# A change to a kernel

A Trainium2 kernel in raw Bass. Each change is traced through the code before it is run; then its result is given, and at the end why.

## The inputs

From the reference program:

~~~python
kernel_name = 'mk_conv_seq_d2_conv_nchw1024_r4_e644af'
~~~

The reference program's inputs, by name, type and shape:

~~~text
x: float32 [4, 256, 16, 16]
L0_conv_w1: float32 [64, 256, 1, 1]
L0_conv_gn1_scale: float32 [64]
L0_conv_gn1_bias: float32 [64]
L0_conv_w_off: float32 [27, 64, 3, 3]
L0_conv_b_off: float32 [27]
L0_conv_w2: float32 [64, 64, 3, 3]
L0_conv_gn2_scale: float32 [64]
L0_conv_gn2_bias: float32 [64]
L0_conv_w3: float32 [256, 64, 1, 1]
L0_conv_gn3_scale: float32 [256]
L0_conv_gn3_bias: float32 [256]
L1_conv_w1: float32 [64, 256, 1, 1]
L1_conv_peg_w: float32 [64, 1, 3, 3]
L1_conv_peg_b: float32 [64]
L1_conv_w2: float32 [64, 64, 3, 3]
L1_conv_w3: float32 [256, 64, 1, 1]
L1_conv_bn1_g: float32 [64]
L1_conv_bn1_b: float32 [64]
L1_conv_bn1_m: float32 [64]
L1_conv_bn1_v: float32 [64]
L1_conv_bn2_g: float32 [64]
L1_conv_bn2_b: float32 [64]
L1_conv_bn2_m: float32 [64]
L1_conv_bn2_v: float32 [64]
L1_conv_bn3_g: float32 [256]
L1_conv_bn3_b: float32 [256]
L1_conv_bn3_m: float32 [256]
L1_conv_bn3_v: float32 [256]
~~~

## The kernel

This version passes the check below.

~~~python
from contextlib import ExitStack
import concourse.bass as bass
from concourse import mybir
P = 128
B, C, H, W = 4, 256, 16, 16
HALVES = 2
B2 = B // HALVES
N = H * W
CB = 64
TAPS = 9
OFF = 3 * TAPS
OFF_ROWS = 32
CH = C // P
PIX = B2 * N
NQ = N // P
T = B2 * NQ
ROWS_Q = H // NQ
PER_SLOT = 3
SLOT_OF = (1, 2, 0)
TURNS = TAPS // PER_SLOT
TAPS_A = 5
BANK = 512
V_MAIN = BANK // CB
UNITS = T * HALVES
ROOT_AT, NORMALISE_AT = 20, 22
WHOLE = UNITS - HALVES
THIRDS = tuple((i, j) for i in range(WHOLE) for j in range(TURNS)) + tuple(
    (WHOLE + h, j) for j in range(TURNS) for h in range(HALVES))
def third_after(t, k):
    return THIRDS.index((HALVES * t + 1, k // PER_SLOT)) + 1
def products_before(i, j):
    return i + 1 if i < WHOLE else WHOLE + HALVES * j + i - WHOLE + 1
HP, WP = H + 2, W + 2
EPS = 1e-5
QMAX = float(2 ** 15 - 1)
LEAST_MAX = 1e-12
ROUND = 1.5 * 2.0 ** 23
QUOTS = 3
SQRT2 = 1.4142135623730951
LEAST_POWER = 2.0 ** -14
F32 = mybir.dt.float32
BF16 = mybir.dt.bfloat16
I32 = mybir.dt.int32
U8 = mybir.dt.uint8
I8 = mybir.dt.int8
ALU = mybir.AluOpType
ACT = mybir.ActivationFunctionType
AX_X = mybir.AxisListType.X
(V_GN1S, V_GN1B, V_GN2S, V_GN2B, V_GN3S, V_GN3B, V_PEGB, V_BOFF, V_BNG, V_BNB, V_BNM, V_BNV) = (
    0, 1, 2, 3, 4, 8, 12, 13, 14, 18, 22, 26)
V_COLS = 30
Q_W1, Q_PEG, Q_W2, Q_W3 = 0, CH * CB, CH * CB + TAPS, CH * CB + TAPS + TAPS * CB
Q_COLS = Q_W3 + C
C_FOLD, C_COORD, C_ID, C_AVG8, C_DEV8 = 0, CB, CB + H, CB + H + P, CB + H + 2 * P
C_COLS = C_DEV8 + P
PIECES = ((0, 0, 0, 1), (0, 0, 1, 1), (1, 0, 0, 2), (0, 1, 0, 2), (1, 1, 0, 2))
IDLE = (7, 2, 3, 4, 8, 5, 1, 7, 7, 5, 0, 6, 0, 6, 0, 2, 0, 3)
def build(nc, x, first, pairs, consts, woff, grid, w2, w3, wq, out):
    with ExitStack() as ctx:
        def sb(name, shape, dt=F32):
            return ctx.enter_context(nc.sbuf_tensor(name, shape, dt))
        def ps(name, shape):
            return ctx.enter_context(nc.psum_tensor(name, shape, F32))
        def sem(name):
            return ctx.enter_context(nc.semaphore(name))
        x_sb = sb("x_sb", [P, CH, B2, HALVES, N])
        first_sb = sb("first_sb", [P, CH * CB + V_COLS])
        w1_sb = first_sb[:, 0:CH * CB].rearrange("p (c o) -> p c o", c=CH)
        vec = first_sb[:, CH * CB:CH * CB + V_COLS]
        consts_sb = sb("consts_sb", [P, C_COLS])
        pairs_sb = sb("pairs_sb", [P, 2 * P])
        avg2, dev2 = pairs_sb[:, 0:P], pairs_sb[:, P:2 * P]
        ident = consts_sb[:, C_ID:C_ID + P]
        avg8 = consts_sb[:, C_AVG8:C_AVG8 + P]
        dev8 = consts_sb[:, C_DEV8:C_DEV8 + P]
        fold = consts_sb[:, C_FOLD:C_FOLD + CB]
        coord = consts_sb[:, C_COORD:C_COORD + H]
        woff_sb = sb("woff_sb", [P, TAPS, CB])
        grid_sb = sb("grid_sb", [CB, PIX])
        w2_sb = sb("w2_sb", [P, TAPS * CB])
        w3_sb = sb("w3_sb", [P, HALVES, C])
        wq_sb = sb("wq_sb", [P, Q_COLS])
        wq_mag = sb("wq_mag", [P, Q_COLS])
        wq_sign = sb("wq_sign", [P, Q_COLS])
        wqb = sb("wqb", [P, Q_COLS], BF16)
        w1q = sb("w1q", [P, CH * CB])
        w3q = sb("w3q", [P, C])
        pegq = sb("pegq", [P, TAPS, CB], BF16)
        feat = sb("feat", [P, B2, HP, WP])
        feat_flat = sb("feat_flat", [P, PIX])
        om_sb = sb("om_sb", [P, PIX])
        omt_sb = sb("omt_sb", [P, B2, NQ, HALVES, OFF_ROWS])
        mask = sb("mask", [P, B2, NQ, HALVES, TAPS])
        hats = sb("hats", [P, T, HALVES, 2, TAPS, H])
        g_rows = [sb(f"g_rows{i}", [P, TAPS, H, W]) for i in range(3)]
        g_cols = [[sb(f"g_cols{t}{h}", [P, TAPS * NQ, P]) for h in range(HALVES)] for t in range(T)]
        v_sb = sb("v_sb", [P, B, NQ, TAPS, CB])
        feat2 = sb("feat2", [P, B2, N])
        spent = [g_cols[0][h][:].rearrange("p k n -> p (k n)") for h in range(HALVES)]
        SIZE = CH * PIX * HALVES
        def pieces(t):
            return t.rearrange("p (c b h n) -> p c b h n", c=CH, b=B2, h=HALVES)
        y0 = pieces(spent[0][:, 0:SIZE])
        act = sb("act", [P, B2, N])
        quot, res = (pieces(g_cols[1][h][:].rearrange("p k n -> p (k n)")[:, 0:SIZE]) for h in range(HALVES))
        pads = [sb(f"pad{i}", [P, B2, HALVES, HP, WP], BF16) for i in range(2)]
        raw = sb("raw", [P, B2, N])
        zeros = sb("zeros", [P, P], BF16)
        zero_sb = sb("zero_sb", [P, 1])
        one_sb = sb("one_sb", [P, 1])
        minus_round = sb("minus_round", [P, 1])
        plus_round = sb("plus_round", [P, 1])
        eps_sb = sb("eps_sb", [P, 1])
        stats = sb("stats", [P, B2, 4, 6])
        mv = sb("mv", [P, B2, 4, 2])
        var = sb("var", [P, B2, 4])
        dev_sb = sb("dev_sb", [P, B2, 4])
        std = sb("std", [P, B2, 4])
        rstd = sb("rstd", [P, B2, 4])
        gn_scale = sb("gn_scale", [P, B2, 4])
        mean_gamma = sb("mean_gamma", [P, B2, 4])
        gn_bias = sb("gn_bias", [P, B2, 4])
        bn_std = sb("bn_std", [P, 4])
        bn_inv = sb("bn_inv", [P, 4])
        bn_off = sb("bn_off", [P, 4])
        piece_max = sb("piece_max", [P, B2, 4])
        mx = sb("mx", [P, 5, B2])
        unused = sb("unused", [P, B2 * P])
        least_scale = sb("least_scale", [P, 1])
        first_max = sb("first_max", [P, 5])
        first_scale = sb("first_scale", [P, 5])
        q_inv = sb("q_inv", [P, 5])
        q_scale = sb("q_scale", [P, 5])
        q_floor = sb("q_floor", [P, 1])
        bn_minus = sb("bn_minus", [P, 2])
        bn_mul = sb("bn_mul", [P, 4])
        slot = [ps(f"slot{i}", [P, 2 * BANK]) for i in range(3)]
        both_acc = ps("acc", [P, B2 * BANK])
        acc = [both_acc[:, BANK * b2:BANK * b2 + BANK] for b2 in range(B2)]
        small = [slot[2][:, BANK * b2:BANK * b2 + BANK] for b2 in range(B2)]
        first_in, pairs_in, consts_in, woff_in, grid_in, w2_in, w3_in, wq_in, stored = (
            sem(n) for n in ("first_in", "pairs_in", "consts_in", "woff_in", "grid_in", "w2_in", "w3_in", "wq_in", "stored"))
        x_in = [[sem(f"x_in{b2}{c}") for c in range(CH)] for b2 in range(B2)]
        zeros_ready = sem("zeros_ready")
        pads_zero = sem("pads_zero")
        bn_var_ready = sem("bn_var_ready")
        bn_std_ready = sem("bn_std_ready")
        conv1_done = sem("conv1_done")
        mv_ready = sem("mv_ready")
        sums_done = sem("sums_done")
        sq_ready = sem("sq_ready")
        sq_done = sem("sq_done")
        mean_done = sem("mean_done")
        var_ready = sem("var_ready")
        std_ready = sem("std_ready")
        gn_ready = sem("gn_ready")
        feat_ready = sem("feat_ready")
        flat_ready = sem("flat_ready")
        om_done = sem("om_done")
        om_ready = sem("om_ready")
        om_rest_ready = sem("om_rest_ready")
        omt_done = sem("omt_done")
        omt_ready = sem("omt_ready")
        mask_ready = sem("mask_ready")
        diff_ready = sem("diff_ready")
        abs_ready = sem("abs_ready")
        hats_made = sem("hats_made")
        relu1_ready = sem("relu1_ready")
        hats_ready = sem("hats_ready")
        v_done = sem("v_done")
        v_ready = sem("v_ready")
        g_ready = sem("g_ready")
        turned = sem("turned")
        g_copied = sem("g_copied")
        sampled = sem("sampled")
        feat2_ready = sem("feat2_ready")
        conv3_done = sem("conv3_done")
        norm3_ready = sem("norm3_ready")
        half_read = sem("half_read")
        sign_ready = sem("sign_ready")
        wq_ready = sem("wq_ready")
        placed = sem("placed")
        max_ready = sem("max_ready")
        max_spread = sem("max_spread")
        relu_ready = sem("relu_ready")
        quot_ready = sem("quot_ready")
        quot_by_act = sem("quot_by_act")
        inv_ready = sem("inv_ready")
        whole_by_act = sem("whole_by_act")
        whole_by_dve = sem("whole_by_dve")
        lo_ready = sem("lo_ready")
        hi_ready = sem("hi_ready")
        qconv_done = sem("qconv_done")
        raw_ready = sem("raw_ready")
        act_ready = sem("act_ready")
        sum_ready = sem("sum_ready")
        half_ready = sem("half_ready")
        res_ready = sem("res_ready")
        chain = sem("dve_chain")
        block = ctx.enter_context(nc.Block())
        def window(tile, b2, k):
            dy, dx = k // 3, k % 3
            return tile[:, b2, dy:dy + H, dx:dx + W]
        def inner(tile, b2):
            return tile[:, b2, 1:1 + H, 1:1 + W]
        def image(t):
            return t.rearrange("p (y x) -> p y x", y=H)
        def conv3_out(c, h, b2):
            if b2 == 1 and c == 0:
                return acc[h][:, 0:N]
            bank = c * (1 - b2)
            return slot[h][:, BANK * bank:BANK * bank + N]
        def vars_of(b2):
            return small[0][:, 16:20] if b2 == 0 else slot[1][:, BANK:BANK + 4]
        def sums_of(n, b2):
            return acc[0][:, N:N + 8] if n == 3 else small[b2][:, 0:8]
        SPREADS = (0, 1, 3, 4, 5)
        def spread_of(n, b2):
            return small[0][:, P + P * b2:2 * P + P * b2]
        def last_out(c, b2):
            return ((slot[0], slot[1]), (both_acc, slot[2]))[b2][c][:].rearrange("p (h n) -> p h n", h=HALVES)[:, :, 0:N]
        def rows(h):
            return slice(CB * h, CB * h + CB)
        def flat(t):
            return t.rearrange("p h n -> p (h n)")
        x_v = x.rearrange("(h b) (c p) n -> b c p h n", h=HALVES, c=CH)
        out_v = out.rearrange("(h b) (c p) n -> b c p h n", h=HALVES, c=CH)
        @block.sync
        def _(sp):
            sp.dma_start(first_sb[:], first).then_inc(first_in, 16)
            sp.dma_start(x_sb[:, 1, 0], x_v[0, 1]).then_inc(x_in[0][1], 16)
            sp.dma_start(pairs_sb[:], pairs).then_inc(pairs_in, 16)
            for c in range(CH):
                sp.dma_start(x_sb[:, c, 1], x_v[1, c]).then_inc(x_in[1][c], 16)
            sp.dma_start(woff_sb[:], woff).then_inc(woff_in, 16)
            sp.dma_start(grid_sb[:], grid).then_inc(grid_in, 16)
            sp.dma_start(consts_sb[:], consts).then_inc(consts_in, 16)
            sp.dma_start(w2_sb[:], w2).then_inc(w2_in, 16)
            sp.dma_start(wq_sb[:], wq).then_inc(wq_in, 16)
            sp.dma_start(w3_sb[:], w3).then_inc(w3_in, 16)
            for i, (c, b2, h, n) in enumerate(PIECES):
                sp.wait_ge(res_ready, i + 1)
                if i == len(PIECES) - 1:
                    sp.wait_ge(half_ready, 1)
                sp.dma_start(out_v[b2, c, :, h:h + n], res[:, c, b2, h:h + n]).then_inc(stored, 16)
            sp.wait_ge(stored, 16 * len(PIECES))
        @block.gpsimd
        def _(pool):
            nc.gpsimd.memset(feat[:], 0.0).then_inc(pads_zero, 1)
            for t in pads:
                nc.gpsimd.memset(t[:], 0.0).then_inc(pads_zero, 1)
            for b2 in range(B2):
                pool.wait_ge(feat_ready, b2 + 1)
                nc.gpsimd.tensor_copy(image(feat_flat[:, N * b2:N * b2 + N]), inner(feat, b2)).then_inc(flat_ready, 1)
            pool.wait_ge(wq_ready, 1)
            nc.gpsimd.tensor_tensor(
                pegq[:], fold.unsqueeze(1).to_broadcast([P, TAPS, CB]),
                wqb[:, Q_PEG:Q_PEG + TAPS].unsqueeze(2).to_broadcast([P, TAPS, CB]), ALU.mult).then_inc(placed, 1)
        @block.tensor
        def _(pe):
            def idle(n, bank):
                for _ in range(n):
                    nc.tensor.matmul(bank.rearrange("p (r n) -> p r n", n=P), zeros[:],
                                     zeros[:].unsqueeze(1).to_broadcast([P, BANK // P, P]), start=True, stop=True)
            spare = slot[1][:, BANK:2 * BANK]
            pe.wait_ge(zeros_ready, 1)
            idle(IDLE[0], spare)
            def conv1(b2):
                for c in range(CH):
                    pe.wait_ge(x_in[b2][c], 16)
                    for h in range(HALVES):
                        mm = nc.tensor.matmul(acc[b2][rows(h), 0:N], w1_sb[:, c, :], x_sb[:, c, b2, h, :],
                                              start=(c == 0), stop=(c == CH - 1))
                mm.then_inc(conv1_done, 1)
            def pair_sums(n, b2):
                pe.wait_ge(mv_ready, n)
                nc.tensor.matmul(sums_of(n, b2)[:, 0:2], avg2, mv[:, b2, 0, :], start=True, stop=True)
                nc.tensor.matmul(sums_of(n, b2)[:, 4:5], dev2, mv[:, b2, 0, 0:1], start=True, stop=True
                                 ).then_inc(sums_done, 1)
            pe.wait_ge(first_in, 16)
            conv1(0)
            idle(IDLE[1], spare)
            pe.wait_ge(pairs_in, 16)
            pair_sums(1, 0)
            conv1(1)
            def om_step(b2, s):
                for p in range(2):
                    k = s + TAPS_A * p
                    if k < TAPS:
                        mm = nc.tensor.matmul(slot[0][CB * p:CB * p + CB, BANK * b2:BANK * b2 + N],
                                              woff_sb[:, k, :], window(feat, b2, k), start=(s == 0),
                                              stop=(k in (TAPS_A - 1, TAPS - 1)))
                return mm
            def om_turn(b2):
                pe.wait_ge(om_ready, b2 + 1)
                pe.wait_ge(om_rest_ready, b2 + 1)
                for q in range(NQ):
                    at = N * b2 + P * q
                    mm = nc.tensor.matmul(slot[1][:, BANK * b2 + CB * q:BANK * b2 + CB * q + CB],
                                          om_sb[:, at:at + P], fold, start=True, stop=True)
                mm.then_inc(omt_done, 1)
            v_banks = [small[0], small[1], acc[0], acc[1]]
            def make_v(i):
                b2, q, h = i // 4, i // 2 % 2, i % 2
                pe.wait_ge(flat_ready, b2 + 1)
                if i >= 4:
                    pe.wait_ge(v_ready, i - 3)
                at = N * b2 + P * q
                lhs = feat_flat[rows(h), at:at + P]
                nc.tensor.matmul(v_banks[i % 4], lhs, w2_sb[rows(h), 0:BANK], start=True, stop=True
                                 ).then_inc(v_done, 1)
            def make_last_v(i):
                b2, q, h = i // 4, i // 2 % 2, i % 2
                at = BANK * h + CB * (i // 2)
                return nc.tensor.matmul(slot[0][:, at:at + CB], feat_flat[rows(h), N * b2 + P * q:N * b2 + P * q + P],
                                        w2_sb[rows(h), BANK:TAPS * CB], start=True, stop=True)
            pe.wait_ge(woff_in, 16)
            pe.wait_ge(feat_ready, 1)
            for s in range(TAPS_A):
                mm = om_step(0, s)
                if s == 1:
                    pair_sums(2, 1)
            mm.then_inc(om_done, 1)
            pe.wait_ge(w2_in, 16)
            make_v(0)
            pe.wait_ge(feat_ready, 2)
            for s in range(TAPS_A):
                mm = om_step(1, s)
                if s == 1:
                    pe.wait_ge(consts_in, 16)
                    om_turn(0)
            mm.then_inc(om_done, 1)
            for i in range(1, 4):
                make_v(i)
            om_turn(1)
            for i in range(4):
                make_last_v(i)
            for i in range(4, 2 * T):
                make_v(i)
                mm = make_last_v(i)
            mm.then_inc(v_done, 1)
            def turn(n):
                i, j = THIRDS[n]
                pe.wait_ge(g_ready, products_before(i, j))
                if n < TURNS:
                    pe.wait_ge(v_ready, (5, 6, 2 * T + 1)[n])
                else:
                    pe.wait_ge(g_copied, n - TURNS + 1)
                for k in range(PER_SLOT * j, PER_SLOT * j + PER_SLOT):
                    for q in range(NQ):
                        at = CB * (NQ * (k - PER_SLOT * j) + q)
                        for r in range(HALVES):
                            mm = nc.tensor.transpose(
                                slot[SLOT_OF[n % TURNS]][:, BANK * r + at:BANK * r + at + CB],
                                g_rows[i % 3][rows(r), k, ROWS_Q * q:ROWS_Q * q + ROWS_Q, :],
                                ident[rows(r), CB * r:CB * r + CB])
                mm.then_inc(turned, 1)
            def sample(t, first_tap, last_tap):
                b2, at = t // NQ, P * (t % NQ)
                for k in range(first_tap, last_tap + 1):
                    pe.wait_ge(g_copied, third_after(t, k))
                    for q in range(NQ):
                        for h in range(HALVES):
                            mm = nc.tensor.matmul(
                                acc[b2][rows(h), at:at + P], v_sb[:, B2 * h + b2, q, k, :],
                                g_cols[t][h][:, NQ * k + q, :],
                                start=(k == 0 and q == 0), stop=(k == TAPS - 1 and q == NQ - 1))
                return mm
            def turns(first, last):
                for n in range(first, last + 1):
                    turn(n)
            turns(0, 5)
            sample(0, 0, 4)
            turns(6, 8)
            sample(0, 5, 6)
            turns(9, 11)
            sample(0, 7, 8)
            sample(1, 0, 3)
            turns(12, 14)
            sample(1, 4, 6)
            turns(15, 17)
            sample(1, 7, 8).then_inc(sampled, 1)
            sample(2, 0, 3)
            turns(18, 20)
            pair_sums(3, 0)
            sample(2, 4, 6)
            turns(21, 23)
            sample(2, 7, 8)
            sample(3, 0, 1)
            def conv3(b2):
                pe.wait_ge(feat2_ready, b2 + 1)
                for c in range(CH):
                    if b2 == 1 and c == 1:
                        pe.wait_ge(norm3_ready, 2)
                    for h in range(HALVES):
                        mm = nc.tensor.matmul(conv3_out(c, h, b2), w3_sb[rows(h), h, P * c:P * c + P],
                                              feat2[rows(h), b2, :], start=True, stop=True)
                    mm.then_inc(conv3_done, 1)
            def eight_means(b2):
                pe.wait_ge(mv_ready, 4 + 2 * b2)
                if b2 == 0:
                    nc.tensor.matmul(small[b2][:, 8:12], avg8, mv[:, b2, :, 0], start=True, stop=True)
                mm = nc.tensor.matmul(small[b2][:, 12:16], dev8, mv[:, b2, :, 0], start=True, stop=True)
                if b2 == 1:
                    mm.then_inc(sums_done, 1)
                mm = nc.tensor.matmul(vars_of(b2), avg8, mv[:, b2, :, 1], start=True, stop=False,
                                      skip_group_check=True)
                if b2 == 0:
                    mm.then_inc(sums_done, 1)
            def eight_vars(b2):
                pe.wait_ge(sq_ready, b2 + 1)
                nc.tensor.matmul(vars_of(b2), avg8, dev_sb[:, b2, :], start=False, stop=True,
                                 skip_group_check=True
                                 ).then_inc(sq_done, 1)
                if b2 == 1:
                    nc.tensor.matmul(small[b2][:, 8:12], avg8, mv[:, b2, :, 0], start=True, stop=True
                                     ).then_inc(mean_done, 1)
            def spread_max(n, b2=0):
                biased = n >= 3
                if biased:
                    pe.wait_ge(raw_ready, B2 * (n - 2))
                else:
                    pe.wait_ge(max_ready, SPREADS[n] - (n == 2 and b2 == 0))
                nc.tensor.matmul(spread_of(n, b2), mx[:, n, (b2, B2 - 1)[biased]:(b2, B2 - 1)[biased] + 1].to_broadcast([P, P]), ident,
                                 start=not biased, stop=True, is_transpose=not biased,
                                 skip_group_check=True).then_inc(max_spread, 1)
            def spread_bias(n):
                pe.wait_ge(quot_ready, QUOTS + B2 * (n - 3) + 1)
                nc.tensor.matmul(spread_of(n, 0), bn_off[:, n - 3:n - 2].to_broadcast([P, P]), ident,
                                 start=True, stop=False, skip_group_check=True)
            pe.wait_ge(w3_in, 16)
            pe.wait_ge(g_copied, len(THIRDS))
            conv3(0)
            sample(3, 2, 8).then_inc(sampled, 1)
            eight_means(0)
            pair_sums(5, 1)
            idle(2, acc[0])
            eight_vars(0)
            idle(6, acc[0])
            conv3(1)
            pe.wait_ge(norm3_ready, 3)
            idle(IDLE[5], slot[0][:, BANK:2 * BANK])
            pe.wait_ge(half_read, 1)
            eight_means(1)
            idle(IDLE[6], slot[0][:, BANK:2 * BANK])
            eight_vars(1)
            idle(IDLE[7] + 4, slot[0][:, BANK:2 * BANK])
            spread_max(1)
            idle(IDLE[8], spare)
            for b2 in range(B2):
                for c in range(CH):
                    if b2 == c:
                        pe.wait_ge(whole_by_dve, b2 + 1)
                    else:
                        pe.wait_ge(whole_by_act, b2 + 1)
                    for h in range(HALVES):
                        mm = nc.tensor.matmul(acc[b2][rows(h), 0:N], w1q[:, CB * c:CB * c + CB],
                                              quot[:, c, b2, h, :], start=(c == 0), stop=(c == CH - 1))
                mm.then_inc(qconv_done, 1)
                if b2 == 1:
                    spread_max(2, 0)
                    idle(1, spare)
                    spread_max(2, 1)
            idle(IDLE[9], spare)
            def parts_ready(n, b2):
                pe.wait_ge(lo_ready, HALVES * (B2 * (n - 2) + b2 + 1))
                pe.wait_ge(hi_ready, HALVES * (B2 * (n - 2) + b2 + 1))
            def window_conv(weights, pad, n):
                spread_bias(n + 1)
                for b2 in range(B2):
                    parts_ready(n, b2)
                    for k in range(TAPS):
                        for h in range(HALVES):
                            mm = nc.tensor.matmul(acc[b2][rows(h), 0:N], weights(k), window(pad[:, b2], h, k),
                                                  start=(k == 0), stop=(k == TAPS - 1))
                    mm.then_inc(qconv_done, 1)
                spread_max(n + 1)
                idle(IDLE[11 + 2 * (n - 2)], spare)
            pe.wait_ge(placed, 1)
            window_conv(lambda k: pegq[:, k, :], pads[0], 2)
            window_conv(lambda k: wqb[:, Q_W2 + CB * k:Q_W2 + CB * k + CB], pads[1], 3)
            for b2 in range(B2):
                if b2 == 0:
                    pe.wait_ge(whole_by_dve, 3)
                else:
                    pe.wait_ge(whole_by_act, 3)
                for c in range(CH):
                    for h in range(HALVES):
                        mm = nc.tensor.matmul(last_out(c, b2)[:, h, :], w3q[rows(h), P * c:P * c + P],
                                              quot[:, 0, 0].rearrange("p b n -> p (b n)")[rows(h), N * b2:N * b2 + N],
                                              start=True, stop=True)
                    mm.then_inc(qconv_done, 1)
        @block.scalar
        def _(a):
            a.dma_start(x_sb[:, 0, 0], x_v[0, 0]).then_inc(x_in[0][0], 16)
            nc.scalar.preload_act_table(ACT.Sqrt)
            a.wait_ge(bn_var_ready, 1)
            nc.scalar.activation(bn_std[:], bn_std[:], ACT.Sqrt).then_inc(bn_std_ready, 1)
            def root(done, b2):
                a.wait_ge(var_ready, done)
                nc.scalar.activation(std[:, b2, 0:1], var[:, b2, 0:1], ACT.Sqrt, bias=eps_sb[:, 0:1]
                                     ).then_inc(std_ready, 1)
            def normalise(done, b2, dst, src, ready):
                a.wait_ge(gn_ready, 2 * done)
                nc.scalar.activation(dst, src, ACT.Relu, bias=gn_bias[:, b2, 0:1], scale=gn_scale[:, b2, 0:1]
                                     ).then_inc(ready, 1)
            root(1, 0)
            a.wait_ge(pads_zero, 1)
            normalise(1, 0, inner(feat, 0), image(acc[0][:, 0:N]), feat_ready)
            root(2, 1)
            normalise(2, 1, inner(feat, 1), image(acc[1][:, 0:N]), feat_ready)
            def copy_om_rest(b2):
                a.wait_ge(om_done, b2 + 1)
                nc.scalar.activation(om_sb[CB:P, N * b2:N * b2 + N], slot[0][CB:P, BANK * b2:BANK * b2 + N],
                                     ACT.Copy).then_inc(om_rest_ready, 1)
            def make_mask(b2):
                a.wait_ge(omt_ready, b2 + 1)
                nc.scalar.activation(mask[:, b2], omt_sb[:, b2, :, :, 2 * TAPS:OFF], ACT.Sigmoid
                                     ).then_inc(mask_ready, 1)
            def copy_omt(b2):
                a.wait_ge(omt_done, b2 + 1)
                nc.scalar.activation(omt_sb[:, b2].rearrange("p q h o -> p (q h o)"),
                                     slot[1][:, BANK * b2:BANK * b2 + NQ * CB], ACT.Copy).then_inc(omt_ready, 1)
                make_mask(b2)
            def distance(t):
                a.wait_ge(diff_ready, t - 1)
                v = hats[:, t].rearrange("p h a k y -> p (h a k y)")
                nc.scalar.activation(v, v, ACT.Abs).then_inc(abs_ready, 1)
                a.wait_ge(abs_ready, t - 1)
                nc.scalar.activation(v, v, ACT.Relu, bias=one_sb[:, 0:1], scale=-1.0).then_inc(relu1_ready, 1)
            v_banks = [small[0], small[1], acc[0], acc[1]]
            def copy_v(i):
                b2, q, h = i // 4, i // 2 % 2, i % 2
                a.wait_ge(v_done, i + 1)
                nc.scalar.activation(v_sb[:, B2 * h + b2, q, 0:V_MAIN, :].rearrange("p k o -> p (k o)"),
                                     v_banks[i % 4], ACT.Copy).then_inc(v_ready, 1)
            copy_om_rest(0)
            nc.scalar.preload_act_table(ACT.Sigmoid)
            make_mask(0)
            copy_om_rest(1)
            for i in range(2 * T):
                copy_v(i)
                if i == 3:
                    copy_omt(1)
            a.wait_ge(v_done, 2 * T + 1)
            for h in range(HALVES):
                last = nc.scalar.activation(v_sb[:, B2 * h:B2 * h + B2, :, V_MAIN, :],
                                            slot[0][:, BANK * h:BANK * h + T * CB].rearrange(
                                                "p (b q o) -> p b q o", b=B2, q=NQ), ACT.Copy)
            last.then_inc(v_ready, 1)
            def copy_g(n):
                i, j = THIRDS[n]
                per = PER_SLOT * NQ
                a.wait_ge(turned, n + 1)
                src = slot[SLOT_OF[n % TURNS]][:].rearrange("p (r n) -> p r n", r=HALVES)[:, :, 0:per * CB]
                dst = g_cols[i // HALVES][i % HALVES][:, per * j:per * j + per, :]
                nc.scalar.activation(dst.rearrange("p k (r n) -> p k r n", r=HALVES),
                                     src.rearrange("p r (k n) -> p k r n", k=per), ACT.Copy).then_inc(g_copied, 1)
            for n in range(len(THIRDS)):
                copy_g(n)
                if n == 8:
                    distance(2)
                if n == 11:
                    distance(3)
                    nc.scalar.preload_act_table(ACT.Sqrt)
                if n == 14:
                    a.wait_ge(wq_in, 16)
                    nc.scalar.activation(wq_sign[:], wq_sb[:], ACT.Sign).then_inc(sign_ready, 1)
                if n == ROOT_AT:
                    root(3, 0)
                if n == NORMALISE_AT:
                    normalise(3, 0, feat2[:, 0, :], acc[0][:, 0:N], feat2_ready)
            def norm3(b2, pieces3=(0, 1, 2)):
                a.wait_ge(gn_ready, 2 * (5 + b2))
                for i in pieces3:
                    c, h = i // HALVES, i % HALVES
                    nc.scalar.activation(y0[:, c, b2, h, :], conv3_out(c, h, b2),
                                         ACT.Identity, bias=gn_bias[:, b2, i:i + 1], scale=gn_scale[:, b2, i:i + 1]
                                         ).then_inc(norm3_ready, 1)
            def relu0(b2):
                a.wait_ge(sum_ready, 4 * b2 + 4)
                nc.scalar.activation(flat(y0[:, 0, b2]), flat(y0[:, 0, b2]), ACT.Relu).then_inc(relu_ready, 1)
            def square4(b2):
                a.wait_ge(sums_done, 4 + 2 * b2)
                nc.scalar.activation(dev_sb[:, b2, :], small[b2][:, 12:16], ACT.Square).then_inc(sq_ready, 1)
            def root4(b2):
                a.wait_ge(sq_done, b2 + 1)
                nc.scalar.activation(std[:, b2, :], vars_of(b2), ACT.Sqrt, bias=eps_sb[:, 0:1]
                                     ).then_inc(std_ready, 1)
            square4(0)
            root(4, 1)
            root4(0)
            normalise(4, 1, feat2[:, 1, :], acc[1][:, 0:N], feat2_ready)
            norm3(0)
            square4(1)
            root4(1)
            relu0(0)
            norm3(1)
            relu0(1)
            def high_part(dst, src, done):
                a.wait_ge(quot_ready, done)
                nc.scalar.activation(dst, src, ACT.Copy, scale=256.0).then_inc(hi_ready, 1)
            def byte(t, n, dt):
                return t.bitcast(dt).rearrange("p (n e) -> p n e", e=4)[:, :, n]
            def whole(t):
                nc.scalar.activation(t, t, ACT.Identity, bias=minus_round[:, 0:1]).then_inc(whole_by_act, 1)
            a.wait_ge(inv_ready, 1)
            by_act = flat(quot[:, 1, 0])
            nc.scalar.activation(by_act, flat(y0[:, 1, 0]), ACT.Identity, bias=plus_round[:, 0:1],
                                 scale=q_inv[:, 1:2]).then_inc(quot_by_act, 1)
            a.wait_ge(quot_by_act, 1)
            whole(by_act)
            a.wait_ge(quot_ready, 2)
            whole(flat(quot[:, 0, 1]))
            q2 = quot[:, 0, 0].rearrange("p b n -> p (b n)")
            def high_parts(n, dst):
                for b2 in range(B2):
                    for h in range(HALVES):
                        src = byte(q2[rows(h), N * b2:N * b2 + N], 1, I8)
                        high_part(dst(b2, h), image(src), QUOTS + B2 * (n - 2) + b2 + 1)
            a.wait_ge(pads_zero, 3)
            for n in (2, 3):
                high_parts(n, lambda b2, h: inner(pads[n - 2][CB:P, b2], h))
                for b2 in range(B2):
                    a.wait_ge(raw_ready, B2 * (n - 2) + b2 + 1)
                    nc.scalar.activation(act[:, b2, :], raw[:, b2, :], ACT.Relu, bias=bn_off[:, n - 2:n - 1]
                                         ).then_inc(act_ready, 1)
            a.wait_ge(quot_ready, QUOTS + 3 * B2)
            nc.scalar.activation(q2[:, N:2 * N], q2[:, N:2 * N], ACT.Identity, bias=minus_round[:, 0:1]
                                 ).then_inc(whole_by_act, 1)
            for i, (c, b2, h, n) in enumerate(PIECES):
                a.wait_ge(sum_ready, 4 * B2 + i + 1)
                if i == len(PIECES) - 1:
                    n = 1
                piece = flat(res[:, c, b2, h:h + n])
                nc.scalar.activation(piece, piece, ACT.Relu, bias=bn_off[:, 2 + c:3 + c]).then_inc(res_ready, 1)
        @block.vector
        def _(dve):
            count = [0]
            def settle(ins):
                count[0] += 1
                ins.then_inc(chain, 1)
                dve.wait_ge(chain, count[0])
            def before_next(ins):
                count[0] += 1
                ins.then_inc(chain, 1)
            tt, ts, stt = nc.vector.tensor_tensor, nc.vector.tensor_scalar, nc.vector.scalar_tensor_tensor
            nc.vector.memset(zeros[:], 0.0).then_inc(zeros_ready, 1)
            nc.vector.memset(eps_sb[:], EPS)
            nc.vector.memset(zero_sb[:], 0.0)
            nc.vector.memset(least_scale[:], LEAST_MAX / QMAX)
            nc.vector.memset(one_sb[:], 1.0)
            nc.vector.memset(minus_round[:], -ROUND)
            nc.vector.memset(plus_round[:], ROUND)
            dve.wait_ge(first_in, 16)
            ts(bn_std[:], vec[:, V_BNV:V_BNV + 4], EPS, None, ALU.add).then_inc(bn_var_ready, 1)
            def moments(b2):
                settle(nc.vector.bn_stats(stats[:, b2, 0, :], acc[b2][:, 0:N]))
                nc.vector.bn_aggr(mv[:, b2, 0, :], stats[:, b2, 0, :]).then_inc(mv_ready, 1)
            def pair_var(done, b2):
                dve.wait_ge(sums_done, done)
                sums = sums_of(done, b2)
                ts(var[:, b2, 0:1], sums[:, 4:5], sums[:, 4:5], sums[:, 1:2], ALU.mult, ALU.add
                   ).then_inc(var_ready, 1)
            def pair_scale(done, b2, gamma, beta):
                before_next(tt(mean_gamma[:, b2, 0:1], sums_of(done, b2)[:, 0:1], vec[:, gamma:gamma + 1], ALU.mult))
                dve.wait_ge(std_ready, min(done, 4))
                settle(nc.vector.reciprocal(rstd[:, b2, 0:1], std[:, b2, 0:1]))
                tt(gn_scale[:, b2, 0:1], rstd[:, b2, 0:1], vec[:, gamma:gamma + 1], ALU.mult).then_inc(gn_ready, 1)
                stt(gn_bias[:, b2, 0:1], mean_gamma[:, b2, 0:1], rstd[:, b2, 0:1], vec[:, beta:beta + 1], ALU.mult,
                    ALU.subtract, reverse1=True).then_inc(gn_ready, 1)
            dve.wait_ge(conv1_done, 1)
            moments(0)
            pair_var(1, 0)
            pair_scale(1, 0, V_GN1S, V_GN1B)
            dve.wait_ge(conv1_done, 2)
            moments(1)
            pair_var(2, 1)
            pair_scale(2, 1, V_GN1S, V_GN1B)
            def add_grid(b2):
                dve.wait_ge(om_done, b2 + 1)
                stt(om_sb[0:CB, N * b2:N * b2 + N], slot[0][0:CB, BANK * b2:BANK * b2 + N],
                    vec[0:CB, V_BOFF:V_BOFF + 1], grid_sb[:, N * b2:N * b2 + N], ALU.add, ALU.add
                    ).then_inc(om_ready, 1)
            def differences(t):
                dve.wait_ge(omt_ready, t // NQ + 1)
                return tt(hats[:, t].rearrange("p h a k y -> p h (a k) y"),
                          omt_sb[:, t // NQ, t % NQ, :, 0:2 * TAPS].unsqueeze(3).to_broadcast(
                              [P, HALVES, 2 * TAPS, H]),
                          coord.unsqueeze(1).unsqueeze(1).to_broadcast([P, HALVES, 2 * TAPS, H]), ALU.subtract)
            def make_hats(t):
                v = hats[:, t].rearrange("p h a k y -> p (h a k y)")
                settle(ts(v.bitcast(I32), v.bitcast(I32), 0x7FFFFFFF, None, ALU.bitwise_and))
                ts(v, v, 1.0, 1.0, ALU.min, ALU.subtract).then_inc(hats_made, 1)
            def apply_mask(t):
                if t < NQ:
                    dve.wait_ge(hats_made, t + 1)
                else:
                    dve.wait_ge(relu1_ready, t - 1)
                dve.wait_ge(mask_ready, t // NQ + 1)
                tt(hats[:, t, :, 1], hats[:, t, :, 1],
                   mask[:, t // NQ, t % NQ].unsqueeze(3).to_broadcast([P, HALVES, TAPS, H]), ALU.mult
                   ).then_inc(hats_ready, 1)
            def make_g(i, first_tap=0, last_tap=TAPS - 1):
                t, h = i // HALVES, i % HALVES
                taps = slice(first_tap, last_tap + 1)
                shape = [P, last_tap + 1 - first_tap, H, W]
                dve.wait_ge(hats_ready, t + 1)
                if i >= 3:
                    dve.wait_ge(turned, TURNS * (i - 2))
                tt(g_rows[i % 3][:, taps], hats[:, t, h, 1, taps].unsqueeze(3).to_broadcast(shape),
                   hats[:, t, h, 0, taps].unsqueeze(2).to_broadcast(shape), ALU.mult).then_inc(g_ready, 1)
            dve.wait_ge(grid_in, 16)
            dve.wait_ge(consts_in, 16)
            add_grid(0)
            dve.wait_ge(bn_std_ready, 1)
            settle(nc.vector.reciprocal(bn_std[:], bn_std[:]))
            settle(tt(bn_inv[:], bn_std[:], vec[:, V_BNG:V_BNG + 4], ALU.mult))
            settle(tt(bn_off[:], bn_inv[:], vec[:, V_BNM:V_BNM + 4], ALU.mult))
            settle(tt(bn_off[:], vec[:, V_BNB:V_BNB + 4], bn_off[:], ALU.subtract))
            settle(stt(bn_off[:, 0:1], bn_inv[:, 0:1], vec[:, V_PEGB:V_PEGB + 1], bn_off[:, 0:1], ALU.mult, ALU.add))
            settle(ts(bn_minus[:], bn_off[:, 0:2], -1.0, None, ALU.mult))
            dve.wait_ge(omt_done, 1)
            nc.vector.tensor_copy(omt_sb[:, 0].rearrange("p q h o -> p (q h o)"), slot[1][:, 0:NQ * CB]
                                  ).then_inc(omt_ready, 1)
            settle(differences(0))
            make_hats(0)
            add_grid(1)
            apply_mask(0)
            make_g(0)
            make_g(1)
            settle(differences(1))
            make_hats(1)
            apply_mask(1)
            make_g(2)
            differences(2).then_inc(diff_ready, 1)
            make_g(3)
            differences(3).then_inc(diff_ready, 1)
            apply_mask(2)
            make_g(4)
            make_g(5)
            apply_mask(3)
            def make_third(j, h):
                make_g(WHOLE + h, PER_SLOT * j, PER_SLOT * j + PER_SLOT - 1)
            make_third(0, 0)
            make_third(0, 1)
            make_third(1, 0)
            make_third(1, 1)
            dve.wait_ge(sampled, 1)
            moments(0)
            make_third(2, 0)
            dve.wait_ge(wq_in, 16)
            settle(ts(wq_mag[:].bitcast(I32), wq_sb[:].bitcast(I32), 0x7FFFFFFF, None, ALU.bitwise_and))
            settle(ts(wq_mag[:], wq_mag[:], SQRT2, 1e-20 * SQRT2, ALU.mult, ALU.add))
            pair_var(3, 0)
            make_third(2, 1)
            pair_scale(3, 0, V_GN2S, V_GN2B)
            settle(ts(wq_mag[:].bitcast(I32), wq_mag[:].bitcast(I32), 0x7F800000, None, ALU.bitwise_and))
            settle(ts(wq_mag[:], wq_mag[:], LEAST_POWER, 1.0, ALU.max, ALU.min))
            dve.wait_ge(sign_ready, 1)
            tt(wqb[:], wq_mag[:], wq_sign[:], ALU.mult).then_inc(wq_ready, 1)
            tt(w1q[:], wq_mag[:, Q_W1:Q_W1 + CH * CB], wq_sign[:, Q_W1:Q_W1 + CH * CB], ALU.mult).then_inc(wq_ready, 1)
            def eight_moments(b2):
                for c in range(CH):
                    dve.wait_ge(conv3_done, CH * b2 + c + 1)
                    for h in range(HALVES):
                        last = nc.vector.bn_stats(stats[:, b2, HALVES * c + h, :],
                                                  conv3_out(c, h, b2))
                    settle(last)
                    for i in range(HALVES * c, HALVES * c + HALVES):
                        last = nc.vector.bn_aggr(mv[:, b2, i, :], stats[:, b2, i, :])
                last.then_inc(mv_ready, 1)
            def eight_scale(b2):
                if b2 == 0:
                    dve.wait_ge(std_ready, 5)
                else:
                    dve.wait_ge(mean_done, 1)
                before_next(tt(mean_gamma[:, b2, :], small[b2][:, 8:12], vec[:, V_GN3S:V_GN3S + CH * HALVES],
                               ALU.mult))
                dve.wait_ge(std_ready, 5 + b2)
                settle(nc.vector.reciprocal(rstd[:, b2, :], std[:, b2, :]))
                tt(gn_scale[:, b2, :], rstd[:, b2, :], vec[:, V_GN3S:V_GN3S + CH * HALVES], ALU.mult
                   ).then_inc(gn_ready, 1)
                settle(tt(dev_sb[:, b2, :], rstd[:, b2, :], mean_gamma[:, b2, :], ALU.mult))
                tt(gn_bias[:, b2, :], vec[:, V_GN3B:V_GN3B + CH * HALVES], dev_sb[:, b2, :], ALU.subtract
                   ).then_inc(gn_ready, 1)
            def norm3(b2):
                dve.wait_ge(gn_ready, 2 * (5 + b2))
                ts(y0[:, 1, b2, 1, :], conv3_out(1, 1, b2), gn_scale[:, b2, 3:4],
                   gn_bias[:, b2, 3:4], ALU.mult, ALU.add).then_inc(half_read, 1)
            def add_residual(b2, order):
                for i, normed in order:
                    c, h = i // HALVES, i % HALVES
                    if normed:
                        dve.wait_ge(norm3_ready, 3 * b2 + normed)
                    else:
                        dve.wait_ge(half_read, b2 + 1)
                    last = nc.vector.tensor_tensor_reduce(y0[:, c, b2, h, :], y0[:, c, b2, h, :], x_sb[:, c, b2, h, :],
                                                          1.0, 0.0, ALU.add, ALU.max, piece_max[:, b2, i:i + 1])
                    last.then_inc(sum_ready, 1)
            def largest(b2):
                dve.wait_ge(sum_ready, 4 * b2 + 4)
                if b2 == B2 - 1:
                    nc.vector.tensor_reduce(mx[:, 1, 0:1], piece_max[:].rearrange("p b i -> p (b i)"), AX_X, ALU.max
                                            ).then_inc(max_ready, 1)
                return ts(flat(y0[:, 1, b2]), flat(y0[:, 1, b2]), 0.0, None, ALU.max)
            def make_scale(n, floor):
                dve.wait_ge(max_spread, SPREADS[n])
                cols = B2 * P if n == 2 else P
                settle(nc.vector.tensor_tensor_reduce(unused[:, 0:cols], small[0][:, P:P + cols],
                                                      zero_sb[:].to_broadcast([P, cols]), 1.0 / QMAX,
                                                      floor, ALU.add, ALU.max,
                                                      q_scale[:, n:n + 1]))
                last = nc.vector.reciprocal(q_inv[:, n:n + 1], q_scale[:, n:n + 1])
                if n == 1:
                    last.then_inc(inv_ready, 1)
                    dve.wait_ge(inv_ready, 1)
                else:
                    settle(last)
            eight_moments(0)
            dve.wait_ge(sampled, 2)
            moments(1)
            pair_var(5, 1)
            pair_scale(5, 1, V_GN2S, V_GN2B)
            eight_scale(0)
            norm3(0)
            eight_moments(1)
            add_residual(0, ((3, 0), (0, 1), (1, 2), (2, 3)))
            largest(0)
            eight_scale(1)
            norm3(1)
            add_residual(1, ((3, 0), (0, 1), (1, 2), (2, 3)))
            last = largest(1)
            settle(last)
            make_scale(1, least_scale[:, 0:1])
            def quotient(n, dst, src):
                ts(dst, src, q_inv[:, n:n + 1], ROUND, ALU.mult, ALU.add).then_inc(quot_ready, 1)
            def byte(t, n, dt):
                return t.bitcast(dt).rearrange("p (n e) -> p n e", e=4)[:, :, n]
            def low_part(dst, src, done):
                dve.wait_ge(quot_ready, done)
                nc.vector.tensor_copy(dst, src).then_inc(lo_ready, 1)
            def whole(t, done):
                dve.wait_ge(quot_ready, done)
                ts(t, t, ROUND, None, ALU.subtract).then_inc(whole_by_dve, 1)
            dve.wait_ge(relu_ready, 1)
            quotient(1, flat(quot[:, 0, 0]), flat(y0[:, 0, 0]))
            whole(flat(quot[:, 0, 0]), 1)
            dve.wait_ge(relu_ready, 2)
            quotient(1, flat(quot[:, 0, 1]), flat(y0[:, 0, 1]))
            quotient(1, flat(quot[:, 1, 1]), flat(y0[:, 1, 1]))
            whole(flat(quot[:, 1, 1]), 3)
            q2 = quot[:, 0, 0].rearrange("p b n -> p (b n)")
            def parts(n, srcs, dst):
                if n > 2:
                    done = HALVES * B2 * (n - 2)
                    dve.wait_ge(hi_ready, done)
                    dve.wait_ge(lo_ready, done)
                def quotients(b2):
                    if n > 2:
                        dve.wait_ge(act_ready, B2 * (n - 3) + b2 + 1)
                    quotient(n, q2[:, N * b2:N * b2 + N], srcs[b2])
                def low_parts(b2):
                    for h in range(HALVES):
                        low = byte(q2[rows(h), N * b2:N * b2 + N], 0, U8)
                        low_part(dst(b2, h), image(low), QUOTS + B2 * (n - 2) + b2 + 1)
                quotients(0)
                if n == 4:
                    dve.wait_ge(quot_ready, QUOTS + 2 * B2 + 1)
                    ts(q2[:, 0:N], q2[:, 0:N], ROUND, None, ALU.subtract).then_inc(whole_by_dve, 1)
                    quotients(1)
                    before_next(ts(bn_mul[:, 2:4], bn_inv[:, 2:4], q_scale[:, 4:5], None, ALU.mult))
                else:
                    low_parts(0)
                    quotients(1)
                    low_parts(1)
            for b2 in range(B2):
                dve.wait_ge(qconv_done, b2 + 1)
                nc.vector.tensor_reduce(mx[:, 2, b2:b2 + 1], acc[b2][:, 0:N], AX_X, ALU.max,
                                        apply_absolute_value=True).then_inc(max_ready, 1)
                if b2 == 0:
                    settle(ts(q_floor[:], q_inv[:, 1:2], LEAST_MAX / QMAX, None, ALU.mult))
            make_scale(2, q_floor[:, 0:1])
            parts(2, [acc[b2][:, 0:N] for b2 in range(B2)], lambda b2, h: inner(pads[0][0:CB, b2], h))
            settle(tt(q_scale[:, 2:3], q_scale[:, 2:3], q_scale[:, 1:2], ALU.mult))
            settle(tt(bn_mul[:, 0:1], q_scale[:, 2:3], bn_inv[:, 0:1], ALU.mult))
            for n in (3, 4):
                for b2 in range(B2):
                    dve.wait_ge(qconv_done, B2 * (n - 2) + b2 + 1)
                    if n == 4:
                        dve.wait_ge(act_ready, b2 + 1)
                    top = mx[:, n, b2:b2 + 1]
                    least = mx[:, n, b2 - 1:b2] if b2 > 0 else bn_minus[:, n - 3:n - 2]
                    if b2 > 0:
                        dve.wait_ge(raw_ready, B2 * (n - 3) + b2)
                    nc.vector.tensor_tensor_reduce(raw[:, b2, :], acc[b2][:, 0:N],
                                                   bn_mul[:, n - 3:n - 2].to_broadcast([P, N]), 1.0,
                                                   least, ALU.mult, ALU.max, top
                                                   ).then_inc(raw_ready, 1)
                make_scale(n, least_scale[:, 0:1])
                parts(n, [act[:, b2, :] for b2 in range(B2)],
                      (lambda b2, h: inner(pads[1][0:CB, b2], h)))
                if n == 3:
                    settle(tt(bn_mul[:, 1:2], q_scale[:, 3:4], bn_inv[:, 1:2], ALU.mult))
                    tt(w3q[:], wq_mag[:, Q_W3:Q_W3 + C], wq_sign[:, Q_W3:Q_W3 + C], ALU.mult).then_inc(wq_ready, 1)
            dve.wait_ge(chain, count[0])
            for i, (c, b2, h, n) in enumerate(PIECES):
                dve.wait_ge(qconv_done, 3 * B2 + CH * b2 + c + 1)
                stt(res[:, c, b2, h:h + n], last_out(c, b2)[:, h:h + n], bn_mul[:, 2 + c:3 + c],
                    y0[:, c, b2, h:h + n], ALU.mult, ALU.add).then_inc(sum_ready, 1)
            dve.wait_ge(sum_ready, 4 * B2 + len(PIECES))
            ts(res[:, c, b2, 1, :], res[:, c, b2, 1, :], bn_off[:, 2 + c:3 + c], 0.0, ALU.add, ALU.max
               ).then_inc(half_ready, 1)
def kernel(**inputs):
    import numpy as np
    import concourse.bacc as bacc
    from concourse.bass_utils import run_bass_kernel_spmd as run
    f = np.float32
    a = {k: np.asarray(v) for k, v in inputs.items()}
    first = np.zeros((P, CH * CB + V_COLS), f)
    first[:, 0:CH * CB] = a["L0_conv_w1"][:, :, 0, 0].reshape(CB, CH, P).transpose(2, 1, 0).reshape(P, CH * CB)
    vec = first[:, CH * CB:]
    def both(col, v):
        vec[:CB, col] = v
        vec[CB:, col] = v
    for col, name in ((V_GN1S, "L0_conv_gn1_scale"), (V_GN1B, "L0_conv_gn1_bias"), (V_GN2S, "L0_conv_gn2_scale"),
                      (V_GN2B, "L0_conv_gn2_bias"), (V_PEGB, "L1_conv_peg_b")):
        both(col, a[name])
    for col, name in ((V_GN3S, "L0_conv_gn3_scale"), (V_GN3B, "L0_conv_gn3_bias")):
        vec[:, col:col + CH * HALVES] = np.repeat(a[name].reshape(CH, P).T, HALVES, axis=1)
    for h in range(HALVES):
        vec[OFF_ROWS * h:OFF_ROWS * h + OFF, V_BOFF] = a["L0_conv_b_off"]
    for col, p in ((V_BNG, "g"), (V_BNB, "b"), (V_BNM, "m"), (V_BNV, "v")):
        both(col, a["L1_conv_bn1_" + p])
        both(col + 1, a["L1_conv_bn2_" + p])
        vec[:, col + 2:col + 4] = a["L1_conv_bn3_" + p].reshape(CH, P).T
    consts = np.zeros((P, C_COLS), f)
    eye = np.eye(P, dtype=f)
    consts[:, C_ID:C_ID + P] = eye
    pairs = np.zeros((P, 2 * P), f)
    for g, t, at_avg, at_dev in ((2, pairs, 0, P), (8, consts, C_AVG8, C_DEV8)):
        mean = np.kron(np.eye(P // g, dtype=f), np.full((g, g), 1.0 / g, f))
        t[:, at_avg:at_avg + P] = mean
        t[:, at_dev:at_dev + P] = eye - mean
    for p in range(2):
        consts[CB * p:CB * p + CB, C_FOLD:C_FOLD + CB] = eye[0:CB, 0:CB]
    consts[:, C_COORD:C_COORD + H] = np.arange(H, dtype=f)
    woff = np.zeros((HALVES, CB, TAPS, HALVES, OFF_ROWS), f)
    for h in range(HALVES):
        woff[h, :, :, h, 0:OFF] = a["L0_conv_w_off"].reshape(OFF, CB, TAPS).transpose(1, 2, 0)
    grid = np.zeros((HALVES, OFF_ROWS, B2, H, W), f)
    for k in range(TAPS):
        grid[:, k] = np.arange(W, dtype=f) + (k % 3 - 1)
        grid[:, TAPS + k] = (np.arange(H, dtype=f) + (k // 3 - 1))[:, None]
    w2 = np.zeros((HALVES, CB, TAPS * CB), f)
    w2[:] = a["L0_conv_w2"].reshape(CB, CB, TAPS).transpose(1, 2, 0).reshape(CB, TAPS * CB)
    w3 = np.zeros((HALVES, CB, HALVES, C), f)
    for h in range(HALVES):
        w3[h, :, h] = a["L0_conv_w3"][:, :, 0, 0].T
    wq = np.zeros((HALVES, CB, Q_COLS), f)
    wq.reshape(P, Q_COLS)[:, Q_W1:Q_W1 + CH * CB] = a["L1_conv_w1"][:, :, 0, 0].reshape(CB, CH, P).transpose(
        2, 1, 0).reshape(P, CH * CB)
    wq[:, :, Q_PEG:Q_PEG + TAPS] = a["L1_conv_peg_w"].reshape(CB, TAPS)
    wq[:, :, Q_W2:Q_W2 + TAPS * CB] = a["L1_conv_w2"].reshape(CB, CB, TAPS).transpose(1, 2, 0).reshape(CB, TAPS * CB)
    wq[:, :, Q_W3:Q_W3 + C] = a["L1_conv_w3"][:, :, 0, 0].T
    arrays = {
        "x": np.ascontiguousarray(a["x"]).reshape(B, C, N), "first": first, "pairs": pairs, "consts": consts,
        "woff": woff.reshape(P, TAPS, CB), "grid": grid.reshape(CB, PIX), "w2": w2.reshape(P, TAPS * CB),
        "w3": w3.reshape(P, HALVES, C), "wq": wq.reshape(P, Q_COLS),
    }
    nc = bacc.Bacc("TRN2", target_bir_lowering=False, num_devices=1)
    args = [nc.dram_tensor(k, v.shape, F32, kind="ExternalInput").ap() for k, v in arrays.items()]
    out = nc.dram_tensor("out", (B, C, N), F32, kind="ExternalOutput").ap()
    build(nc, *args, out)
    r = run(nc, [arrays], core_ids=[0])
    return r.results[0]["out"].reshape(B, C, H, W)
~~~

## The check

Each version is built for the chip and then run in the instruction-level simulator with its race detector on. The run must end, and the outputs must be finite and agree with the reference within bounds. A version can fail by a data race, a semaphore race, a deadlock, NaN or inf, wrong values, a read of memory that it has not written, or a refusal by the build. The simulator fills memory that was never written with NaN and refuses most reads of bytes that still belong to an earlier tile. The race detector takes semaphore waits and drains, with what follows from them, as order. Queue order serves between TensorE's matmuls and transposes, except in the row-tile case below; on another engine it does not order a compute instruction's write after an earlier compute instruction's read, whatever the distance. It also counts as data races, when nothing orders them, two engines on one PSUM bank and 32-partition quadrant, reads included; two matmuls from different row tiles of one tiling mode into one bank and quadrant; and two Pool instructions in which different Q7 cores both read or both write the same 16 partitions, the cores being counted from each operand's start partition. A wait on an engine's compute instruction covers its earlier compute instructions. Most reads of SBUF or PSUM bytes last written under another tensor's name are refused, padding included.

## Change 1, to the kernel above

~~~diff
--- before.py
+++ after.py
@@ -318,19 +318,18 @@
             pe.wait_ge(feat_ready, 1)
             for s in range(TAPS_A):
                 mm = om_step(0, s)
-                if s == 1:
+                if s == 0:
                     pair_sums(2, 1)
             mm.then_inc(om_done, 1)
-            pe.wait_ge(w2_in, 16)
-            make_v(0)
             pe.wait_ge(feat_ready, 2)
             for s in range(TAPS_A):
                 mm = om_step(1, s)
-                if s == 1:
+                if s == 0:
                     pe.wait_ge(consts_in, 16)
                     om_turn(0)
             mm.then_inc(om_done, 1)
-            for i in range(1, 4):
+            pe.wait_ge(w2_in, 16)
+            for i in range(4):
                 make_v(i)
             om_turn(1)
             for i in range(4):
~~~

### Trace

1. The diff, in order.
 - Inside the loop of `om_step(0, s)`, `pair_sums(2, 1)` moves from after s=1 to after s=0. It touches slot[2] bank 1 columns 0:2 and 4:5, `mv_ready` and `sums_done`.
 - `pe.wait_ge(w2_in, 16)` and `make_v(0)` leave the place between the two om loops. They touch slot[2] bank 0, `flat_ready` and `v_done`.
 - Inside the loop of `om_step(1, s)`, the `consts_in` wait and `om_turn(0)` move from after s=1 to after s=0. They touch slot[1] bank 0 columns 0:128, `om_ready`, `om_rest_ready` and `omt_done`.
 - The `w2_in` wait now precedes `for i in range(4): make_v(i)`.

2. Can `pair_sums(2, 1)` block one step earlier? It waits `mv_ready` >= 2. DVE reaches that through `moments(0)`, `pair_var(1, 0)`, `pair_scale(1, 0)`, `conv1_done` >= 2 and `moments(1)`. `conv1(1)` and `pair_sums(1, 0)` were both issued before the loop, and none of those links needs an om product. The wait is satisfiable.

3. Does it disturb the open accumulation? `om_step(0, 0)` opens k=0 on partitions 0:64 and k=5 on 64:128 of slot[0] bank 0, both with start=True. The pair sums start in slot[2] bank 1, and `first_mm` clears only its own 2 KiB bank, by the Trainium skill's PSUM page. Steps s=1..4 still accumulate: k=1..4 and k=6..8. At s=4, k=9 is skipped, so `mm` is the k=4 product and carries `om_done`, as before. The earlier products on the queue are covered by it.

4. Who else uses slot[2] bank 1 at that time? Nobody before DVE `pair_var(2, 1)`, which waits `sums_done` >= 2. The next TensorE write there is `make_v(1)`. It follows `feat_ready` >= 2, which follows `gn_ready` >= 4, incremented after the DVE reads of `sums_of(2, 1)`. The bank is free by then.

5. Can `om_turn(0)` after `om_step(1, 0)` deadlock? It needs `om_ready` 1 and `om_rest_ready` 1. Both follow `om_done` 1, given at the end of the first loop. DVE gets to `add_grid(0)` after `pair_scale(2, 1)`, `grid_in` and `consts_in`, and `std_ready` 2 comes from ACT `root(2, 1)`. ACT reaches `copy_om_rest(0)` after `normalise(2, 1, ...)`. Neither asks for `om_done` 2 or `v_done` 1. No cycle arises.

6. Is there a bank conflict in the second loop? `om_step(1, 0)` writes slot[0] bank 1, while DVE and ACT read slot[0] bank 0 after `om_done` 1. `om_turn(0)` writes slot[1] bank 0. DVE then copies it after `omt_done` 1 while TensorE does s=1..4 in slot[0] bank 1. All are separate banks. The `om_step(1, ...)` group stays in its own bank, so its `has_written` bits survive the turn: q=0 and q=1 clear bits in slot[1] bank 0 only, and each is a single complete product.

7. The late `make_v(0)`: does anyone need `v_done` 1 earlier? Only ACT `copy_v(0)` waits it, after `copy_om_rest(0)`, `make_mask(0)` and `copy_om_rest(1)`. `make_mask(0)` needs `omt_ready` 1, from DVE after `omt_done` 1. `copy_om_rest(1)` needs `om_done` 2, which now precedes `make_v(0)` on TensorE. ACT then copies i=0..3 and runs `copy_omt(1)`.

8. Does `om_turn(1)` still proceed? It follows four V products and waits `om_ready` 2 and `om_rest_ready` 2. DVE runs `differences(0)`, `make_hats(0)`, then `add_grid(1)` on `om_done` 2, without needing V. The last trips, i=4..7, wait `v_ready` i-3 = 1..4. Those come from `copy_v(0..3)`, given `v_done` 1..4. Counts match: eight `make_v` increments plus one final make 9.

9. WAR for `make_v(0)` in slot[2] bank 0: the readers of `sums_of(1, 0)` precede `gn_ready` 2, `feat_ready` 1 and `flat_ready` 1, and the last is still waited inside `make_v`. `make_v(2)` and `make_v(3)` overwrite acc[0] and acc[1], whose ACT reads end with `feat_ready` 1 and 2, both waited.

10. Is `w2_sb` read before its wait? Every `make_v` and `make_last_v` stands after `pe.wait_ge(w2_in, 16)`. `consts_in` is waited before the first read of `fold`. Row tiles: `make_v(0)` keeps slot[2] bank 0 and `make_v(1)` bank 1, while i=4 reuses bank 0 with the same h=0. `make_last_v` puts h in bank h. The parity is untouched.

11. Weighing: only independent TensorE work changes place, and every wait travels with its consumer. The riskiest access is `om_turn(0)` beginning with just one om step of cover; its two waits on `om_ready` and `om_rest_ready` close it, while `feat_ready` 2 closes the V writes into the reused banks. No fault was found, so a pass is expected.

Verdict before the run: it passes the check (chance of passing: 96 in 100).

### Result

The version passed the check. It also gave the right result on a Trainium2 chip.

## Why change 1 passed

A near version failed with a data race:

~~~text
PsumBankConflict: PSUM bank conflict (core 0): DVE READ(slot2) and the earlier PE WRITE(slot2) both use PSUM bank 5, partitions 0-31, and nothing orders them: the earlier instruction is PE instruction #32 and engine DVE is only synchronized with PE instructions through #25.
Prior Instruction I-133 :  PE Matmult wait:S[flat_ready]>=1 out=[dt.float32@slot2_set+512:[[1024, 128], [1, 512]]] in=[dt.float32@w2_sb_set+36864:[[576, 64], [1, 512]], dt.float32@feat_flat_set+32768:[[512, 64], [1, 128]]] start_tensor_calc=True stop_tensor_calc=True tile_size=(64, 128) tile_position=(64, 0)  update:S[v_done]++1
[cut]
~~~

From that version to this one:

~~~diff
--- before.py
+++ after.py
@@ -319,18 +319,16 @@
             for s in range(TAPS_A):
                 mm = om_step(0, s)
-                if s == 1:
+                if s == 0:
                     pair_sums(2, 1)
             mm.then_inc(om_done, 1)
-            pe.wait_ge(w2_in, 16)
-            for i in (0, 1):
-                make_v(i)
             pe.wait_ge(feat_ready, 2)
             for s in range(TAPS_A):
                 mm = om_step(1, s)
-                if s == 1:
+                if s == 0:
                     pe.wait_ge(consts_in, 16)
                     om_turn(0)
             mm.then_inc(om_done, 1)
-            for i in (2, 3):
+            pe.wait_ge(w2_in, 16)
+            for i in range(4):
                 make_v(i)
             om_turn(1)
~~~

The easiest place to break is `make_v(1)`. It writes `small[1]`, which is slot[2] bank 1, the same bank `pair_sums(2, 1)` fills and DVE reads in `pair_var(2, 1)` and `pair_scale(2, 1, ...)`. `make_v` itself waits only for `flat_ready` >= 1 when b2 is 0, and that follows `feat_ready` 1, which says nothing about the second pair's sums.

The guard is `pe.wait_ge(feat_ready, 2)`, which stands before all the `make_v` calls. `feat_ready` 2 comes from `normalise(2, 1, ...)`, which waits `gn_ready` >= 4. DVE increments that after its reads of `sums_of(2, 1)`, and a wait on an engine's compute instruction covers its earlier compute instructions.

The near version ran `for i in (0, 1): make_v(i)` before that wait. Its message shows a matmul into `slot2_set+512` at tile position (64, 0) waiting only `flat_ready` >= 1, which fits `make_v(1)`. DVE is named as the reader of that bank, likely one of the two reads of the sums, since the reading instruction is cut. The deciding rule, that two engines on one PSUM bank and quadrant need an order, comes from the check and the message, and the Trainium skill's PSUM page agrees. The other moves only shift independent TensorE work, and their own waits remain.

The trace in hindsight. The forecast was right. Step 4 decided it: it named `make_v(1)` as the next write to slot[2] bank 1 and closed it through `feat_ready` >= 2 and `gn_ready` >= 4. Step 9 does the same for slot[2] bank 0 and the two acc banks. Step 11 ranks `om_turn(0)` as the riskiest access, while the near run shows the exposed place was `make_v(1)`; the step still names the `feat_ready` 2 guard. The pass settles that neither the earlier `om_turn(0)` nor the later `make_v(0)` makes a cycle, and the version also gave the right result on a chip.

To carry over. When PSUM-writing matmuls move across a semaphore wait, check for each bank whether that wait was what ordered another engine's earlier reads of it, because the matmul's own wait may cover only its inputs.
